# A change to a kernel

A Trainium2 kernel in raw Bass for eight cores. Each change is traced through the code before it is run; then its result is given, and at the end why.

## The inputs

The reference program's inputs, by name, type and shape, before any split over the cores:

~~~text
x: float32 [16, 128, 256]
ctx_512: float32 [16, 128, 64]
L0_xattn_Wc: float32 [256, 256]
L0_xattn_bc: float32 [256]
L0_ffn_gate_w: float32 [8, 256]
L0_ffn_w1: float32 [8, 256, 176]
L0_ffn_w3: float32 [8, 256, 176]
L0_ffn_w2: float32 [8, 176, 256]
L0_ffn_sw1: float32 [256, 352]
L0_ffn_sw3: float32 [256, 352]
L0_ffn_sw2: float32 [352, 256]
L1_ffn_router_w: float32 [256, 32]
L1_ffn_router_bias: float32 [32]
L1_ffn_w_gate: float32 [32, 256, 128]
L1_ffn_w_up: float32 [32, 256, 128]
L1_ffn_w_down: float32 [32, 128, 256]
L1_ffn_sw_gate: float32 [256, 256]
L1_ffn_sw_up: float32 [256, 256]
L1_ffn_sw_down: float32 [256, 256]
L2_xattn_Wq: float32 [256, 256]
L2_xattn_Wkv_expand: float32 [512, 64]
L2_xattn_Wout: float32 [256, 256]
L2_ffn_w_gate_up: float32 [2048, 256]
L2_ffn_w_proj: float32 [256, 1024]
L3_ffn_gate_w: float32 [8, 256]
L3_ffn_gate_bias: float32 [8]
L3_ffn_shared_gw: float32 [704, 256]
L3_ffn_shared_dw: float32 [256, 352]
L3_ffn_up_w: float32 [8, 352, 256]
L3_ffn_down_w: float32 [8, 256, 176]
~~~

## The kernel

This version passes the check below. Parts that the changes do not touch are left out, as marked.

~~~python
from collections import namedtuple
from contextlib import ExitStack
import numpy as np
import concourse.bass as bass
from concourse import mybir
from concourse.alu_op_type import AluOpType as ALU
F32 = mybir.dt.float32
F32R = mybir.dt.float32r
BF16 = mybir.dt.bfloat16
ACT = mybir.ActivationFunctionType
AX = mybir.AxisListType.X
CORES = 8
# ... lines 13 to 32 left out
        self.rows = 3 * d
        self.m = ng * (d + 1)
        self.nk = 4 if own_kv else 1
        self.scale = float(np.float32(1.0) / np.sqrt(np.float32(d)))
        self.unit, self.step = UNITS * index, step
ATT = {
    "A0": Attention("A0", 0, 16, 2, False, "x", False, 0, "A0", 0),
    "A1": Attention("A1", 1, 8, 4, False, "x", True, 2, "A1", 8),
    "A2": Attention("A2", 2, 16, 2, True, "q", False, None, "A2", 24),
    "A3": Attention("A3", 3, 8, 4, False, "x", True, 6, "A1", 32),
}
def order(ng):
    res = [("T", 0, 0), ("K", 3, 0), ("F", 0, 0), ("F", 0, 1), ("T", 1, 0), ("K", 1, 0)]
    res += [e for s in range(2, ng) for e in (("F", 0, s), ("K", 1, 0))] + [("F", 1, 0), ("R", 0, 0), ("K", 1, 0), ("F", 1, 1)]
    for n in range(UNITS):
        beside = [("F", 1, s) for s in range(2, ng)] + [("T", 2, 0)] if n == 0 else []
        beside += [("R", n + 1, 0)] if n + 1 < UNITS else []
        beside += [("F", n + 2, s) for s in range(ng)] + [("T", n + 3, 0)] if n + 2 < UNITS else []
        each = -(-len(beside) // ng)
        for s in range(ng):
            res += [("S", n, s)] + [e for e in beside[s * each:(s + 1) * each] if e[1] < UNITS]
            if s:
                res.append(("P", n, s - 1))
            elif n:
                res.append(("P", n - 1, ng - 1))
            if s == 1 and n:
                res.append(("O", n - 1, 0))
    return res + [("P", UNITS - 1, ng - 1), ("O", UNITS - 1, 0)]
def with_others(stages, others, start, every=1):
    res = []
    for i, e in enumerate(stages):
        j, odd = divmod(i - start, every)
        res += [e] + ([others[j]] if odd == 0 and 0 <= j < len(others) else [])
    return res
def with_quant(stages, chunks, start):
    if not chunks:
        return stages
    n = len(chunks) + 3
    at = [start + round(j * (len(stages) - 1 - start) / n) for j in range(n)]
    res = []
    for i, e in enumerate(stages):
        res.append(e)
        for j in range(n):
            if at[j] == i:
                res += [(q, chunks[j - late], 0) for q, late in (("Qo", 3), ("Qk", 2), ("Qs", 1), ("Qw", 1), ("Qa", 0), ("Qg", 0))
                        if 0 <= j - late < len(chunks)]
    return res
N_GU = KD * 2 * 8 * P
TQ_G = 64
TQ_C = 512
N_TQ = (N_GU + 8 * D) // TQ_C
LOW_BY_DVE = range(4, 6)
H_START, H_EVERY, W_START = 12, 3, 32
TQ_F0, TQ_A1, TQ_F1 = 2, 5, 1
BEFORE_A2 = TQ_F0 + TQ_A1 + TQ_F1
ORDER = {"A0": with_others(with_others(order(2), [("H", i, 0) for i in range(4)] + [("L", 0, 0)] + [("H", i, 0) for i in LOW_BY_DVE],
                                       H_START, H_EVERY), [("W", i, 0) for i in LOW_BY_DVE], W_START, 2),
         "A1": with_others(with_quant(order(4), range(TQ_F0, TQ_F0 + TQ_A1), 4), [("M", 0, 0), ("M", 1, 0)], 8),
         "A2": with_quant(order(2), range(BEFORE_A2, N_TQ), 0), "A3": order(4)}
TURNED = {a: [e[:2] for e in ORDER[a] if e[0] in ("T", "R", "O", "Qs")] for a in ORDER}
EI = 176
SHARED = 2 * EI
HIDDEN = SHARED + 8 * EI
NB8 = -(-HIDDEN // P)
HPAD = NB8 * P
NB32 = 34
NBQ = 8
W_UP, W_DOWN, W_C = KD * P, 2 * KD * P, 2 * KD * P + D
class Experts:
    def __init__(self, blocks, step, w, stats, route):
        self.n, self.step, self.w, self.stats, self.route = blocks, step, w, stats, route
F0 = Experts(NB8, 0, 0, 1, 0)
F1 = Experts(NB32, NB8, NB8, 3, 1)
F2 = Experts(NBQ, NB8 + NB32, None, 5, None)
F3 = Experts(NB8, NB8 + NB32 + NBQ, NB8 + NB32, 7, 2)
FFN = {"F0": F0, "F1": F1, "F2": F2, "F3": F3}
NW = 2 * NB8 + NB32
# ... lines 110 to 121 stand in the diff
LW_C = sum(LIN_N[k] * LIN_K[k] for k in LIN_N)
TURNS = ["wc", "F0", "F1", "wq", "wout", "F2", "F3"]
TURN_LN = {"F0": 1, "F1": 3, "wq": 4, "F2": 5, "F3": 7}
PRODUCTS = ["wc", "F0", "F1", "wq", "wout", "F3"]
ROUTER = {"F0": "gate0", "F1": "router1", "F3": "gate3"}
FIRST_TILE_EARLY = ("F1", "F3")
KEYS1_AT = 3
KEYS2_AT = 4
KEYS2_UNITS = range(KEYS2_AT + 4, KEYS2_AT + 4 + 3 * UNITS, 3)
SEMAPHORES = (
    "ld_x0 ld_x1 ld_c ld_b ld_lw st_out0 st_out1 const ident mask pad lwh lwl chain "
    "bn ag ve rs ep "
    "ln_xn ln_t ln_hi ln_lo ln_mm ln_out wcb "
    "re wgt wts wtt wtk sel sw "
    "kx kt k2 vu kv_t kv_hi kv_lo kv_mm kv_out ku_hi ku ku_t k2own "
    "axn qh qhi qlo tq q1 f mx rq q2 st ex pv ot tb rd on o qpad "
    "w0 w1 w2 w3 whi wlo wlo_dve gate gu sil mul wb ah al dn ones sq ss ms rms acc "
    "ld_q0 ld_q1 group q_w q_g q_a q_sum q_s q_k q_d q_r q_out"
).split()
Semaphores = namedtuple("Semaphores", SEMAPHORES)
QUANT_AT = {F0: (range(KEYS1_AT, KEYS1_AT + 2 * TQ_F0, 2), 0),
            F1: (range(KEYS2_UNITS[-1] + 3, KEYS2_UNITS[-1] + 3 + 4 * TQ_F1, 4), TQ_F0 + TQ_A1)}
QUANT_STEPS = (("Qa", 0), ("Qg", 2), ("Qs", 2), ("Qw", 3), ("Qk", 3), ("Qd", 4), ("Qo", 5))
def ge(eng, semaphore, value):
    if value > 0:
        eng.wait_ge(semaphore, value)
def build(nc, x, ctx, lw, bias_c, bias_r, bias_g, wb, qw, out):
    stack = ExitStack()
    with stack:
        def sb(name, shape, dt=F32, where=stack):
            return where.enter_context(nc.sbuf_tensor(name, shape, dt))
        X = sb("X", [P, NT, D])
        CTX = sb("CTX", [P, NT, CD])
        XN = sb("XN", [P, NT, D])
        AO = sb("AO", [P, NT, D])
        XT = sb("XT", [P, 2, KD, T], F32R)
        LW = sb("LW", [P, 2, LW_C], F32R)
        WS = sb("WS", [P, RAW, W_C])
        WH = sb("WH", [P, RING, W_C], F32R)
        WL = sb("WL", [P, RING, W_C], F32R)
        IDENT = sb("IDENT", [P, P])
        GROUP = sb("GROUP", [P, P], BF16)
        IDENTR = sb("IDENTR", [P, P], F32R)
        MQ = sb("MQ", [P, 4 * P], F32R)
        MK = sb("MK", [P, 4 * P], F32R)
        ONES = sb("ONES", [P, 2])
        ONE_SILU = sb("ONE_SILU", [P, 2])
        BC = sb("BC", [P, D])
        BR = sb("BR", [P, 32])
        BG = sb("BG", [P, 8])
        ST6 = sb("ST6", [P, NT, 6])
        MV = sb("MV", [P, NT, 2])
        VE = sb("VE", [P, NT])
        RS = sb("RS", [P, NT])
        HALF = sb("HALF", [P, NT])
        LG = sb("LG", [P, NT, 32])
        WTS = sb("WTS", [P, NT, 2 * HALF_E], F32R)
        WT = sb("WT", [2 * HALF_E, T], F32R)
        SEL8 = sb("SEL8", [2 * HALF_E, HPAD], F32R)
        SEL32 = sb("SEL32", [2 * HALF_E, HALF_E], F32R)
        RT = [sb(f"RT{i}", [P, NT, 32]) for i in range(3)]
        R8 = [sb(f"R8_{i}", [P, NT, 8]) for i in range(6)]
        R1 = sb("R1", [P, NT])
        RI = sb("RI", [P, NT])
        RD = sb("RD", [P, 2, 16])
        ON = sb("ON", [P, 2, P])
        QX = sb("QX", [P, UNITS, BANK], F32R)
        KS1 = {"A1": sb("KS1_A1", [P, UNITS, 4 * P], F32R)}
        VU = {"A1": sb("VU_A1", [P, UNITS, 4, 36])}
        WQ = sb("WQ", [P, N_GU + NBQ * D], F32R)
        KU = sb("KU", [P, 2, BANK], F32R)
        KK = sb("KK", [P, NT, D])
        KX = KU[:, 0]
        XTC = KU[0:CD, 1].rearrange("p (h t) -> p h t", h=2)
        with ExitStack() as first_keys:
            KS1["A0"] = sb("KS1_A0", [P, UNITS, 2 * P], F32R, first_keys)
            VU["A0"] = sb("VU_A0", [P, UNITS, 2, 34], F32, first_keys)
# ... lines 199 to 215 left out
        S = Semaphores(*(stack.enter_context(nc.semaphore(n)) for n in SEMAPHORES))
# ... lines 217 to 229 left out
        def routed_at(f, i):
            return max(0, i - 2) + {F0: 0, F1: NB8 - 2, F2: 0, F3: NB8 + NB32 - 4}[f]
        def routed(f):
            return f in (F0, F1, F3)
        def down_bank(f, t):
            return B[5][:, bass.ts(t, D)] if f is F1 else B[6 + t][:, 0:D]
# ... lines 236 to 259 left out
        def _(sp):
# ... lines 261 to 276 left out
            for idx in range(RAW, NW):
# ... lines 278 to 282 left out
                for c in range(2, N_TQ):
                    before = c - 2
                    if before < TQ_F0:
                        after = QUANT_AT[F0][0][before] + 3 + AHEAD + RAW
                    elif before < TQ_F0 + TQ_A1:
                        after = F0.n - 1 + AHEAD + RAW
                    elif before < BEFORE_A2:
                        after = F1.w + QUANT_AT[F1][0][before - TQ_F0 - TQ_A1] + 3 + AHEAD + RAW
                    else:
                        after = F1.w + F1.n - 1 + AHEAD + RAW
# ... lines 293 to 300 left out
        def _(pool):
# ... lines 302 to 362 left out
            def split_low(idx):
                pool.wait_ge(S.whi, idx + 1)
                nc.gpsimd.tensor_tensor(WL[:, idx % RING], WS[:, idx % RAW], WH[:, idx % RING].bitcast(F32),
# ... lines 366 to 396 left out
            def early(f):
                for i in range(EARLY):
                    split_low(f.w + AHEAD + i)
            def experts(f):
                for i in range(f.n):
                    ahead = f.w + i + AHEAD
                    if FIRST_SPLIT <= ahead < NW and not (f is not F0 and i < EARLY):
                        split_low(ahead)
                    if f is F1:
# ... lines 406 to 461 left out
        def _(act):
            def split_high(idx):
                act.wait_ge(WSEM[idx % RAW], 16 * (idx // RAW + 1))
                if idx >= RING:
                    act.wait_ge(S.dn, step_of(idx - RING) + 1)
                nc.scalar.copy(WH[:, idx % RING], WS[:, idx % RAW]).then_inc(S.whi, 1)
# ... lines 468 to 514 left out
                    if stage == "T":
                        act.wait_ge(S.tq, u0 + 1)
                        if n >= 2:
                            act.wait_ge(S.f, q0 - a.ng)
                        nc.scalar.copy(QXT1[:, n % 2], B[4 + TURNED[a.name].index(("T", n)) % 2][:]).then_inc(S.q1, 1)
                        if n + 1 < UNITS:
                            query_high(a, xbase, n + 1)
                    if stage == "R":
                        act.wait_ge(S.rq, u0 + 1)
                        if n >= 2:
                            act.wait_ge(S.st, q0 - a.ng)
                        nc.scalar.copy(QXT2[:, n % 2], B[4 + TURNED[a.name].index(("R", n)) % 2][:]).then_inc(S.q2, 1)
                    if stage == "S":
                        act.wait_ge(S.st, q0 + s + 1)
                        ge(act, S.pv, q0 + s - 3)
                        nc.scalar.activation(EX[:, (q0 + s) % 4], B[2 + s % 2][:], ACT.Exp, scale=a.scale).then_inc(S.ex, 1)
                    if stage == "P" and s == a.ng - 1:
                        act.wait_ge(S.pv, q0 + a.ng)
                        if n >= 2:
                            act.wait_ge(S.tb, u0 - 1)
                        nc.scalar.copy(OT[0:a.m, n % 2], B[6 + n % 2][0:a.m]).then_inc(S.ot, 1)
                    quant(stage, n)
                    if stage == "H":
                        split_high(n)
                    if stage == "L":
                        act.wait_ge(S.ld_lw, 16)
                        nc.scalar.copy(LW[:, 0], LWRAW[:]).then_inc(S.lwh, 1)
                    if stage == "M":
                        act.wait_ge(S.mask, 2)
                        nc.scalar.copy((MQ, MK)[n][:], (KK, AO)[n][:].rearrange("p t d -> p (t d)")).then_inc(S.mask, 1)
            def exponentials(f):
                if f is F0:
                    act.wait_ge(S.re, 1)
                    nc.scalar.activation(R8[1][:], R8[0][:], ACT.Exp).then_inc(S.ep, 1)
                else:
                    act.wait_ge(S.ln_out, out_at("F1" if f is F1 else "F3") + 1)
                    n = 32 if f is F1 else 8
                    nc.scalar.activation((RT if f is F1 else R8)[0][:], LG[:, :, 0:n], ACT.Exp).then_inc(S.ep, 1)
            def own_keys(at):
                if at == 0:
                    act.wait_ge(S.kv_t, 1)
                    nc.scalar.copy(XTC[:, 0], B[6][0:CD, 0:T]).then_inc(S.kv_hi, 1)
                if at == 3:
                    a = ATT["A2"]
                    act.wait_ge(S.vu, 3)
                    for t in range(NT):
                        act.wait_ge(S.kv_mm, t + 1)
                        of_v = B[6 + t][:, D:].rearrange("p (u g j d) -> p u g j d", u=2, g=a.ng, j=4)
                        for u in range(2):
                            for g in range(a.ng):
                                c = g * (a.d + 1)
                                nc.scalar.copy(VU["A2"][:, 2 * t + u, 4 * g:4 * g + 4, c:c + a.d], of_v[:, u, g])
                        nc.scalar.copy(KK[:, t], B[6 + t][:, 0:D]).then_inc(S.kv_out, 1)
                if at + KEYS2_AT - 4 in KEYS2_UNITS:
                    n = KEYS2_UNITS.index(at + KEYS2_AT - 4)
                    act.wait_ge(S.ku_t, n + 1)
                    act.wait_ge(S.pad, 3)
                    a = ATT["A2"]
                    for g in range(a.ng):
                        row = slice(g * a.slot, (g + 1) * a.slot)
                        last = nc.scalar.copy(KS2[row, n, :, g], B[6 + n % 2][row].rearrange("p (j k) -> p j k", j=4))
                    last.then_inc(S.k2own, 1)
            def experts(f):
                def silu(i):
                    n = f.step + i
                    act.wait_ge(S.gate, n + 1)
                    ge(act, S.mul, n - 2)
                    nc.scalar.activation(SIL[:, n % 3], B[n % 2][:, 0:T], ACT.Silu).then_inc(S.sil, 1)
                def hidden_high(i):
                    n = f.step + i
                    act.wait_ge(S.mul, n + 1)
                    if f is F2:
                        ge(act, S.ss, i - 1)
                        nc.scalar.activation(SQ[:, i % 2], hidden(n), ACT.Square).then_inc(S.sq, 1)
                    ge(act, S.dn, n - 2)
                    nc.scalar.copy(AH[:, n % 3], hidden(n)).then_inc(S.ah, 1)
                def token_weights():
                    act.wait_ge(S.wtt, f.route + 1)
# ... lines 593 to 611 stand in the diff
            act.wait_ge(S.ident, 1)
            nc.scalar.copy(IDENTR[:], IDENT[:]).then_inc(S.ident, 1)
            attention(ATT["A0"], 0)
            high("wc")
            high("F0")
            exponentials(F0)
            experts(F0)
            early(F1)
            attention(ATT["A1"], UNITS)
            high("F1")
            exponentials(F1)
            experts(F1)
            high("wq")
            early(F3)
            attention(ATT["A2"])
            first_silu()
            high("wout")
            high("F2")
            experts(F2)
            attention(ATT["A3"], 2 * UNITS)
            high("F3")
            exponentials(F3)
            experts(F3)
        @block.vector
        def _(dve):
            linked = [0]
            def link(ins):
                ins.then_inc(S.chain, 1)
                linked[0] += 1
                dve.wait_ge(S.chain, linked[0])
            def stats(k, t):
                n = NT * k + t
                nc.vector.bn_stats(ST6[:, t], X[:, t]).then_inc(S.bn, 1)
                dve.wait_ge(S.bn, n + 1)
                nc.vector.bn_aggr(MV[:, t], ST6[:, t]).then_inc(S.ag, 1)
                dve.wait_ge(S.ag, n + 1)
                nc.vector.tensor_scalar(VE[:, t:t + 1], MV[:, t, 1:2], LN_EPS, None, ALU.add).then_inc(S.ve, 1)
            def normalise(k, t, cols, signal):
                dve.wait_ge(S.rs, NT * k + t + 1)
                nc.vector.tensor_scalar(XN[:, t, cols], X[:, t, cols], MV[:, t, 0:1], RS[:, t:t + 1],
                                        ALU.subtract, ALU.mult).then_inc(signal, 1)
            def keys(name):
                a, j = ATT[name], key_index(name)
                kx = KX.rearrange("p (c s) -> p c s", s=a.slot)
                of_ctx = CTX[:].rearrange("p b (c d) -> p (b c) d", d=a.d)
                dve.wait_ge(S.ld_c, 16)
                ge(dve, S.kt, j)
                nc.vector.memset(kx[:, :, a.rows:].bitcast(F32), -1.0)
                nc.vector.tensor_copy(kx[:, :, a.d:2 * a.d], of_ctx)
                link(nc.vector.tensor_copy(kx[:, :, 0:a.d], of_ctx))
                nc.vector.tensor_tensor(kx[:, :, 2 * a.d:3 * a.d], of_ctx, kx[:, :, 0:a.d].bitcast(F32),
                                        ALU.subtract).then_inc(S.kx, 1)
            def turn(name):
                if name in TURN_LN and name not in FIRST_TILE_EARLY:
                    for t in range(NT):
                        normalise(TURN_LN[name], t, slice(0, D), S.ln_xn)
                for t in range(NT):
                    if name in FIRST_TILE_EARLY and t:
                        normalise(TURN_LN[name], t, slice(0, D), S.ln_xn)
                    dve.wait_ge(S.ln_hi, turn_at(name) + t + 1)
                    hi = XT[:, 0, :, tokens(t)]
                    nc.vector.tensor_tensor(XT[:, 1, :, tokens(t)], turn_bank(name, t)[:, 0:D].rearrange("p (c q) -> p c q", c=KD),
                                            hi.bitcast(F32), ALU.subtract).then_inc(S.ln_lo, 1)
            def product(name, stats_of=None):
                for t in range(NT):
                    dve.wait_ge(S.ln_mm, mm_at(name) + t + 1)
                    got = B[2 + t][:, 0:D]
                    if name == "wq":
                        nc.vector.tensor_copy(AO[:, t], got).then_inc(S.ln_out, 1)
                        continue
                    if name == "wc":
                        dve.wait_ge(S.wcb, t + 1)
                    nc.vector.tensor_tensor(X[:, t], got, X[:, t], ALU.add).then_inc(S.ln_out, 1)
                    dve.wait_ge(S.ln_out, out_at(name) + t + 1)
                    stats(stats_of, t)
            def logits(f):
                name = {F0: "F0", F1: "F1", F3: "F3"}[f]
# ... lines 689 to 692 left out
                nc.vector.tensor_scalar(LG[:, :, 0:n], got, 1.0 if f is F0 else -1.0, None, ALU.mult).then_inc(S.ln_out, 1)
                if f is F0:
# ... lines 695 to 714 left out
            def route_of_8(f, part):
                r0, r1, r5 = R8[0][:], R8[1][:], R8[5][:]
                soft = f is F0
# ... lines 718 to 740 left out
            def weights_in_two(v, at, n):
                high, low = WTS[:, :, at:at + n], WTS[:, :, HALF_E + at:HALF_E + at + n]
                link(nc.vector.tensor_copy(high, v))
                nc.vector.tensor_tensor(low, v, high.bitcast(F32), ALU.subtract).then_inc(S.wgt, 1)
# ... lines 745 to 812 left out
                    dve.wait_ge(S.q_w, c + 1)
                    nc.vector.tensor_tensor(QS[:, k], QK[:, k], QW[:, k], ALU.subtract).then_inc(S.q_d, 1)
                    dve.wait_ge(S.q_d, c + 1)
                    nc.vector.tensor_tensor(QK[:, k], QW[:, k], QS[:, k], ALU.add).then_inc(S.q_r, 1)
            def attention(a, to_stats=None):
                dve.wait_ge(S.qpad, a.index + 1)
                for n in range(2):
                    queries(a, n)
                on = a.index // 2 * UNITS
                for stage, n, s in ORDER[a.name]:
                    u0, q0 = a.unit + n, a.step + n * a.ng
                    if stage == "F":
                        dve.wait_ge(S.f, q0 + s + 1)
                        maxima = slots(QX[:, n], a)[:, :, :, a.rows]
                        jn = 4 // a.ng
                        of_step = B[s % 2][:].rearrange("p (j g k) -> p j g k", j=jn, g=a.ng)
                        maxima = maxima[:, s * jn:(s + 1) * jn]
                        nc.vector.tensor_reduce(maxima, of_step, AX, ALU.max).then_inc(S.mx, 1)
                        if n < 2 and s == a.ng - 1:
                            queries(a, n + 2)
                    if stage == "O":
                        b, cols = n // 2, bass.ts(n % 2, P)
                        if a.to_x and n == 2:
                            dve.wait_ge(S.qhi, a.unit + 2)
                            normalise(to_stats, 0, slice(0, D), S.ln_xn)
                        dve.wait_ge(S.tb, u0 + 1)
                        bank = B[4 + TURNED[a.name].index(("O", n)) % 2]
                        got = bank[:, 0:4 * a.m].rearrange("p (j g c) -> p j g c", j=4, g=a.ng)
                        rd = RD[:, n % 2, 0:4 * a.ng].rearrange("p (j g) -> p j g", j=4)
                        nc.vector.reciprocal(rd, got[:, :, :, a.d]).then_inc(S.rd, 1)
                        dve.wait_ge(S.rd, u0 + 1)
                        dst = ON[:, n % 2] if a.to_x else AO[:, b, cols]
                        done = nc.vector.tensor_tensor(heads(dst, a), got[:, :, :, 0:a.d],
                                                       rd.unsqueeze(3).to_broadcast([P, 4, a.ng, a.d]), ALU.mult)
                        if a.to_x:
                            done.then_inc(S.on, 1)
                            dve.wait_ge(S.on, on + n + 1)
                            done = nc.vector.tensor_tensor(X[:, b, cols], X[:, b, cols], ON[:, n % 2], ALU.add)
                        done.then_inc(S.o, 1)
                        if a.to_x and n % 2:
                            dve.wait_ge(S.o, u0 + 1)
                            stats(to_stats, b)
                    if stage in ("Qs", "Qk"):
                        quant(stage, n, B[4 + TURNED[a.name].index(("Qs", n)) % 2])
                    if stage == "W":
                        dve.wait_ge(S.whi, n + 1)
                        nc.vector.tensor_tensor(WL[:, n % RING], WS[:, n % RAW], WH[:, n % RING].bitcast(F32),
                                                ALU.subtract).then_inc(S.wlo_dve, 1)
            def own_keys():
                dve.wait_ge(S.kv_hi, 1)
                nc.vector.tensor_tensor(XTC[:, 1], B[6][0:CD, 0:T], XTC[:, 0].bitcast(F32), ALU.subtract).then_inc(S.kv_lo, 1)
            def experts(f, to_stats=None):
                def weigh(i):
                    n = f.step + i
                    dve.wait_ge(S.sil, n + 1)
                    dve.wait_ge(S.wb, routed_at(f, i) + 1)
                    nc.vector.tensor_tensor(SIL[:, n % 3], B[4][:, 0:T], SIL[:, n % 3], ALU.mult).then_inc(S.sw, 1)
                def mul(i):
                    n = f.step + i
                    if routed(f) and i >= 2:
                        weigh(i)
                        dve.wait_ge(S.sw, routed_at(f, i) + 1)
                    else:
                        dve.wait_ge(S.sil, n + 1)
                    dve.wait_ge(S.gu, n + 1)
                    ge(dve, S.al, n - 1)
                    nc.vector.tensor_tensor(hidden(n), B[2 + n % 2][:, 0:T], SIL[:, n % 3], ALU.mult).then_inc(S.mul, 1)
                def low(i):
                    n = f.step + i
                    dve.wait_ge(S.ah, n + 1)
                    ge(dve, S.dn, n - 2)
                    nc.vector.tensor_tensor(AL[:, n % 3], hidden(n), AH[:, n % 3].bitcast(F32), ALU.subtract).then_inc(S.al, 1)
                def route(part):
                    if f is F1:
                        route_of_32(f, part)
                    elif f is not F2:
                        route_of_8(f, part)
# ... lines 890 to 912 stand in the diff
                    for t in range(NT):
                        nc.vector.tensor_scalar(R1[:, t:t + 1], B[4 + t][:, 0:1], 1.0 / (f.n * P), RMS_EPS,
                                                ALU.mult, ALU.add).then_inc(S.ms, 1)
                for t in range(NT):
                    at = NT * (F0, F1, F2, F3).index(f) + t
                    if f is F2:
                        dve.wait_ge(S.rms, t + 1)
                        done = nc.vector.scalar_tensor_tensor(out=X[:, t], in0=B[6 + t][:, 0:D], scalar=RI[:, t:t + 1],
                                                              in1=X[:, t], op0=ALU.mult, op1=ALU.add)
                    else:
                        done = nc.vector.tensor_tensor(X[:, t], down_bank(f, t), X[:, t], ALU.add)
                    done.then_inc(S.acc, 1)
                    if to_stats:
                        dve.wait_ge(S.acc, at + 1)
                        stats(to_stats, t)
            nc.vector.memset(XT[:, 0].bitcast(F32), 1.0)
            nc.vector.memset(ONES[:], 1.0).then_inc(S.ones, 1)
            for t in range(NT):
                dve.wait_ge((S.ld_x0, S.ld_x1)[t], 16)
                stats(0, t)
                if t == 0:
                    keys("A0")
            attention(ATT["A0"])
            turn("wc")
            product("wc", 1)
            turn("F0")
            experts(F0, 2)
            attention(ATT["A1"], 3)
            turn("F1")
            experts(F1, 4)
            turn("wq")
            product("wq")
            attention(ATT["A2"])
            turn("wout")
            product("wout", 5)
            turn("F2")
            experts(F2, 6)
            attention(ATT["A3"], 7)
            turn("F3")
            experts(F3)
        @block.tensor
        def _(pe):
            def three(res, l_hi, l_lo, r_hi, r_lo, first=True, last=True, halves=False):
                nc.tensor.matmul(res, l_hi, r_hi, start=first, stop=False, skip_group_check=halves)
                nc.tensor.matmul(res, l_hi, r_lo, start=False, stop=False, skip_group_check=halves)
                return nc.tensor.matmul(res, l_lo, r_hi, start=False, stop=last, skip_group_check=halves)
            def keep_clock(n, bank, by, of):
                for _ in range(n):
                    nc.tensor.matmul(bank[:, 0:of.shape[1]], by, of, start=True, stop=True)
            def keys(name, bank):
                j = key_index(name)
                pe.wait_ge(S.kx, j + 1)
                for n in range(UNITS):
                    last = nc.tensor.transpose(bank[:, tokens(n)], KX[:, tokens(n)].bitcast(F32), IDENT[:])
                last.then_inc(S.kt, 1)
            def turn(name):
                for t in range(NT):
                    if name not in ("wc", "wout") and t == (name in FIRST_TILE_EARLY):
                        keep_clock(IDLE_TURN[name], B[1], IDENTR[:], KS1["A0" if name == "F0" else "A1"][:, 0])
                    if name in TURN_LN:
                        pe.wait_ge(S.ln_xn, xn_at(name) + t + 1)
                        src = XN
                    else:
                        a = ATT["A0" if name == "wc" else "A2"]
                        pe.wait_ge(S.o, a.unit + 2 * t + 2)
                        src = AO
                    for c in range(KD):
                        last = nc.tensor.transpose(turn_bank(name, t)[:, tokens(c)], src[:, t, tokens(c)], IDENT[:])
                    last.then_inc(S.ln_t, 1)
                    if name in FFN and (t == 0 or name == "F2"):
                        keep_clock(2, B[1], IDENTR[:], KS1["A0" if name == "F0" else "A1"][:, 0])
            def router(name):
                n, at = LIN_N[ROUTER[name]], LIN_AT[ROUTER[name]]
                for t in range(NT):
                    res = B[5][:, bass.ts(t, n)]
                    for part in range(2):
                        pe.wait_ge((S.ln_hi, S.ln_lo)[part], turn_at(name) + t + 1)
# ... lines 990 to 1011 left out
            def attention(a):
# ... lines 1013 to 1058 left out
                for stage, n, s in ORDER[a.name]:
# ... lines 1060 to 1063 left out
                    elif stage == "F":
                        for_maxima(n, s)
                    elif stage == "R":
                        pe.wait_ge(S.mx, a.step + (n + 1) * a.ng)
                        queries("R", n, S.rq)
                    elif stage == "S":
# ... lines 1070 to 1073 left out
                    elif stage == "P":
                        values(n, s)
                    elif stage == "Qs":
                        quant(n, turned("Qs", n))
                    elif stage == "K":
                        keep_clock(n, B[3], IDENTR[:], KS1["A1" if a.index else "A0"][:, 0])
                    elif stage == "O":
# ... lines 1081 to 1093 left out
                    for t in range(NT):
                        three(B[6 + t][:], XTC[:, 0, tokens(t)], XTC[:, 1, tokens(t)], LW[0:CD, 0, w],
                              LW[0:CD, 1, w]).then_inc(S.kv_mm, 1)
                if at + KEYS2_AT - 3 in KEYS2_UNITS:
                    n = KEYS2_UNITS.index(at + KEYS2_AT - 3)
                    pe.wait_ge(S.ku, n + 1)
                    pe.wait_ge(S.kv_out, NT)
                    ge(pe, S.k2own, n - 1)
                    for j in range(4):
                        last = nc.tensor.transpose(B[6 + n % 2][:, tokens(j)], KU[:, n % 2, tokens(j)].bitcast(F32), IDENT[:])
                    last.then_inc(S.ku_t, 1)
            def experts(name):
                f = FFN[name]
                def gate_up(i):
                    n = f.step + i
                    if f is F2:
                        pe.wait_ge(S.q_out, N_TQ)
                    else:
                        pe.wait_ge(*low_done(f.w + i))
                        k = (f.w + i) % RING
                    ge(pe, S.sil, n - 1)
                    if i == 0 and f is not F2:
                        router(name)
                    for bank, side, signal in ((B[n % 2], 0, S.gate), (B[2 + n % 2], 1, S.gu)):
                        if side == 1 and routed(f) and i > TURN_AT:
                            weights_to_hidden(i if i > TURN_AT + 1 else TURN_AT)
                        if side == 1:
                            ge(pe, S.al, n - 1)
                        for part in range(2):
                            if i == 0 and side == 0:
                                pe.wait_ge((S.ln_hi, S.ln_lo)[part], turn_at(name) + NT)
                            for c in range(KD):
                                x, first, final = XT[:, part, c], part == 0 and c == 0, part == 1 and c == KD - 1
                                if f is F2:
                                    w = WQ[:, bass.ts((2 * c + side) * NBQ + i, P)]
                                    last = nc.tensor.matmul(bank[:, 0:T], w, x, start=first, stop=final)
                                    continue
                                at = bass.ds(side * W_UP + c * P, P)
                                last = nc.tensor.matmul(bank[:, 0:T], WH[:, k, at], x, start=first, stop=final)
                                if part == 0:
                                    nc.tensor.matmul(bank[:, 0:T], WL[:, k, at], x, start=False, stop=False)
                        last.then_inc(signal, 1)
                def weights_turned():
                    pe.wait_ge(S.wgt, f.route + 1)
                    for t in range(NT):
                        last = nc.tensor.transpose(B[4][0:2 * HALF_E, tokens(t)], WTS[:, t].bitcast(F32), IDENT[:])
                    last.then_inc(S.wtt, 1)
                def weights_to_hidden(i):
                    if i == 2:
                        pe.wait_ge(S.wtk, f.route + 1)
                        pe.wait_ge(S.sel, 4)
                    ge(pe, S.sw, routed_at(f, i))
                    whose = SEL32[:, i - 2:i - 1].to_broadcast([2 * HALF_E, P]) if f is F1 else SEL8[:, bass.ts(i, P)]
                    nc.tensor.matmul(B[4][:, 0:T], whose, WT[:], start=True, stop=True).then_inc(S.wb, 1)
                def down(i):
                    n = f.step + i
                    pe.wait_ge(S.al, n + 1)
                    if f is F1 and i == 0:
                        pe.wait_ge(S.ln_out, out_at("F1") + 1)
                    for t in range(NT):
                        hi, lo = AH[:, n % 3, tokens(t)], AL[:, n % 3, tokens(t)]
                        if f is F2:
                            res, w = B[6 + t][:, 0:D], WQ[:, bass.ds(N_GU + i * D, D)]
                            nc.tensor.matmul(res, hi, w, start=i == 0, stop=False)
                            last = nc.tensor.matmul(res, lo, w, start=False, stop=i == f.n - 1)
                            continue
                        k = (f.w + i) % RING
                        w_hi, w_lo = WH[:, k, W_DOWN:], WL[:, k, W_DOWN:]
                        last = three(down_bank(f, t), hi, lo, w_hi, w_lo, i == 0 and (f is not F1 or t == 0), i == f.n - 1, f is F1)
                    last.then_inc(S.dn, 1)
                def squares(i):
                    pe.wait_ge(S.sq, i + 1)
                    for t in range(NT):
                        last = nc.tensor.matmul(B[4 + t][:, 0:2], SQ[:, i % 2, tokens(t)], ONES[:], start=i == 0, stop=i == f.n - 1)
                    last.then_inc(S.ss, 1)
                if f is F2:
                    keep_clock(2, B[1], IDENTR[:], KS1["A1"][:, 0])
                for i in range(f.n + LAG):
                    if i < f.n:
                        gate_up(i)
                    if routed(f) and i == TURN_AT + 1:
# ... lines 1175 to 1186 stand in the diff
                        if stage == "Qs":
                            if f is F0:
                                pe.wait_ge(S.k2, 2)
                            else:
                                pe.wait_ge(S.k2own, UNITS)
                            ge(pe, S.q_s, c)
                            quant(c, B[5 if f is F0 else 6])
                    if f is F1:
                        own_keys(i - KEYS2_AT)
            pe.wait_ge(S.ones, 1)
            of_ones = XT[:, 0].rearrange("p c t -> p (c t)")
            keep_clock(IDLE_START, B[1], XT[:, 0, 0, 0:P], of_ones)
            pe.wait_ge(S.ident, 2)
            keys("A0", B[0])
            keep_clock(IDLE_KEYS, B[1], XT[:, 0, 0, 0:P], of_ones)
            attention(ATT["A0"])
            turn("wc")
            product("wc")
            turn("F0")
            experts("F0")
            keep_clock(IDLE_ATT, B[1], IDENTR[:], KS1["A1"][:, 0])
            attention(ATT["A1"])
            turn("F1")
            experts("F1")
            turn("wq")
            product("wq")
            pe.wait_ge(S.mask, 4)
            attention(ATT["A2"])
            turn("wout")
            product("wout")
            turn("F2")
            experts("F2")
            keep_clock(IDLE_ATT, B[1], IDENTR[:], KS1["A1"][:, 0])
            attention(ATT["A3"])
            turn("F3")
            experts("F3")
def _tiles(w):
    return w.reshape(-1, P, w.shape[1]).transpose(1, 0, 2)
def _blocks(gate, up, down):
    n = -(-gate.shape[1] // P)
    res = np.zeros((n, P, W_C), np.float32)
    def padded(w):
        full = np.zeros((n * P, D), np.float32)
        full[:w.shape[0]] = w
        return full
    for at, w in ((0, gate), (W_UP, up)):
        sides = padded(w.T).reshape(n, P, KD, P)
        res[:, :, at:at + KD * P] = sides.transpose(0, 3, 2, 1).reshape(n, P, KD * P)
    res[:, :, W_DOWN:] = padded(down).reshape(n, P, D)
    return res
def _wide(w):
    return w.transpose(1, 0, 2).reshape(D, -1)
def layout(i):
    lin = {"gate0": i["L0_ffn_gate_w"].T, "wc": i["L0_xattn_Wc"].T, "router1": i["L1_ffn_router_w"],
           "wq": i["L2_xattn_Wq"].T, "wkv": i["L2_xattn_Wkv_expand"].T, "wout": i["L2_xattn_Wout"].T,
           "gate3": i["L3_ffn_gate_w"].T}
    lw = np.zeros((P, LW_C), np.float32)
    for k, w in lin.items():
        c, n = LIN_AT[k], LIN_N[k] * LIN_K[k]
        if k == "wkv":
            lw[0:CD, c:c + n] = w
        else:
            lw[:, c:c + n] = _tiles(w).reshape(P, n)
    cat = np.concatenate
    w0 = _blocks(cat([i["L0_ffn_sw1"], _wide(i["L0_ffn_w1"])], 1), cat([i["L0_ffn_sw3"], _wide(i["L0_ffn_w3"])], 1),
                 cat([i["L0_ffn_sw2"], i["L0_ffn_w2"].reshape(-1, D)]))
    w1 = _blocks(cat([i["L1_ffn_sw_gate"], _wide(i["L1_ffn_w_gate"])], 1), cat([i["L1_ffn_sw_up"], _wide(i["L1_ffn_w_up"])], 1),
                 cat([i["L1_ffn_sw_down"], i["L1_ffn_w_down"].reshape(-1, D)]))
    e3, s3 = i["L3_ffn_up_w"].transpose(0, 2, 1), i["L3_ffn_shared_gw"].T
    w3 = _blocks(cat([s3[:, SHARED:], _wide(e3[:, :, 0:EI])], 1), cat([s3[:, 0:SHARED], _wide(e3[:, :, EI:])], 1),
                 cat([i["L3_ffn_shared_dw"].T, i["L3_ffn_down_w"].transpose(0, 2, 1).reshape(-1, D)]))
    qw = cat([_tiles(i["L2_ffn_w_gate_up"].T).reshape(P, -1), _tiles(i["L2_ffn_w_proj"].T).reshape(P, -1)], 1)
    return {"lw": lw, "bias_c": i["L0_xattn_bc"], "bias_r": i["L1_ffn_router_bias"], "bias_g": i["L3_ffn_gate_bias"],
            "wb": cat([w0, w1, w3]), "qw": qw}
def kernel(**inputs):
    import concourse.bacc as _bacc
    from concourse.bass_utils import run_bass_kernel_spmd as _run
# ... lines 1264 to 1273 left out
~~~

## The check

Each version is built for the chip and then run in the instruction-level simulator with its race detector on. The run must end, and the outputs must be finite and agree with the reference within bounds. A version can fail by a data race, a semaphore race, a deadlock, NaN or inf, wrong values, a read of memory that it has not written, or a refusal by the build. The simulator fills memory that was never written with NaN and refuses most reads of bytes that still belong to an earlier tile.

## Change 1, to the kernel above

~~~diff
--- before.py
+++ after.py
@@ -110,12 +110,12 @@
 IDLE_START, IDLE_KEYS, IDLE_ATT = 9, 3, 18
 IDLE_TURN = {"F0": 13, "F1": 6, "wq": 13, "F2": 13, "F3": 6}
 RAW, RING = 4, 8
-LAG = 3
+LAG = 2
 AHEAD = RING - LAG - 1
 HALF_E = 32
 TURN_AT = 3
 FIRST_SPLIT = 6
-EARLY = 4
+EARLY = RING - AHEAD
 LIN_N = {"gate0": 8, "wc": 256, "router1": 32, "wq": 256, "wkv": 512, "wout": 256, "gate3": 8}
 LIN_K = {k: 1 if k == "wkv" else KD for k in LIN_N}
 LIN_AT = {k: sum(LIN_N[j] * LIN_K[j] for j in list(LIN_N)[:i]) for i, k in enumerate(LIN_N)}
@@ -593,19 +593,17 @@
                     nc.scalar.copy(WT[:], B[4][0:2 * HALF_E, 0:T]).then_inc(S.wtk, 1)
                 for i in range(f.n):
                     silu(i)
-                    if routed(f) and i == TURN_AT:
+                    if routed(f) and i == 2:
                         token_weights()
-                    if i >= 1:
-                        hidden_high(i - 1)
                     if routed(f) and FIRST_SPLIT <= f.w + i + AHEAD < NW and not (f is not F0 and i < EARLY):
                         split_high(f.w + i + AHEAD)
+                    hidden_high(i)
                     if f is F0 and i == KEYS1_AT:
                         keys("A1", B[5])
                     for stage, c in quant_stages(f, i):
                         quant(stage, c)
                     if f is F1:
                         own_keys(i - KEYS2_AT)
-                hidden_high(f.n - 1)
             def early(f):
                 for i in range(EARLY):
                     split_high(f.w + AHEAD + i)
@@ -890,23 +888,20 @@
                 route(0)
                 for i in range(f.n):
                     mul(i)
+                    low(i)
                     if i == 0:
                         route(1)
                         if f is F1:
                             route(2)
-                    elif not (routed(f) and i == 2):
-                        low(i - 1)
                     if i == 1 and routed(f):
                         for part in range(3, 6) if f is F1 else (2,):
                             route(part)
-                        low(1)
                     if f is F1 and i == KEYS2_AT:
                         own_keys()
                     if f is F0 and i == KEYS1_AT - 1:
                         keys("A1")
                     for stage, c in quant_stages(f, i):
                         quant(stage, c, B[5 if f is F0 else 6])
-                low(f.n - 1)
                 dve.wait_ge(S.dn, f.step + f.n)
                 if f is F2:
                     dve.wait_ge(S.ss, f.n)
@@ -1175,12 +1170,13 @@
                         weights_to_hidden(i)
                     if f is F2 and i >= LAG:
                         squares(i - LAG)
-                    if i >= LAG and not (routed(f) and i == TURN_AT + 1):
+                    if i >= LAG:
                         down(i - LAG)
                     if routed(f) and i == TURN_AT:
-                        down(i + 1 - LAG)
                         weights_turned()
                         weights_to_hidden(2)
+                    if routed(f) and i == TURN_AT + 1:
+                        weights_to_hidden(i)
                     if f is F0 and i == KEYS1_AT:
                         keys("A1", B[5])
                     for stage, c in quant_stages(f, i):
~~~

### Trace

1. The hunks in order.
   - Constants: `LAG` goes 3→2, so `AHEAD = RING - LAG - 1` goes 4→5. `EARLY` is now `RING - AHEAD` = 3 (was 4). These set WH/WL ring indices (8 slots) and the PE's down lag.
   - ACT `experts`: `token_weights()` moves from i==3 to i==2. `split_high` now stands before `hidden_high(i)`, which was `hidden_high(i - 1)`, and the tail call is gone. Touches B[4], WT, AH, S.wtt, S.wtk, S.mul, S.ah, S.dn.
   - DVE `experts`: `low(i)` follows `mul(i)` at once, and the special cases and the tail go. Touches AL, S.ah, S.al.
   - PE `experts`: `down(i - LAG)` has no exception, `down(i + 1 - LAG)` at i==3 goes, and a block `if routed(f) and i == TURN_AT + 1: weights_to_hidden(i)` is added after the turn block. The added block touches B[4], S.wb, S.sw.

2. Split coverage. Stage "H" splits indices 0..5. In F0 the ACT loop splits i+5 once that is ≥ `FIRST_SPLIT` = 6, so i=1 gives 6, i=2 gives 7, and the last trip gives F0.n+4 = F1.w+4. `early(F1)` gives F1.w+5..F1.w+7, and F1 skips i<3, whose indices are exactly those; i=3 gives F1.w+8. There is no gap and no repeat. Pool's printed `early` and `experts` use the same constants and conditions, so WL follows WH.

3. Can the ring waits lock? At ACT trip i=3, `split_high(8)` waits `S.dn >= 1`. The PE issues `down(0)` at i=2, after `gate_up(2)`; it needs `S.al >= 1`. DVE `low(0)` follows `mul(0)` and needs `S.ah >= 1`, which ACT gives in trip 0 by `hidden_high(0)` after `mul(0)`. In a middle trip i, the split waits for step i-3, whose `down` the PE issues at i-1; that needs `low(i-3)`, long past. `early(F1)` waits on F0's last three downs, which need only finished ACT trips. No cycle appears here.

4. Does moving `token_weights` to ACT trip 2 lock? ACT does `silu(2)`, then waits `S.wtt`, given by `weights_turned` at PE i=3. PE `gate_up(3)` needs `S.sil >= 2` and `S.al >= 2`; `low(1)` follows `mul(1)` and needs `hidden_high(1)` from ACT trip 1. `down(1)` at i=3 needs `S.al >= 2`, also met. `S.wgt` comes from the route parts on DVE at i=1, after `low(1)`; the route bodies are partly left out. ACT then copies WT and raises `S.wtk`, PE issues `weights_to_hidden(2)`, DVE `weigh(2)` and `mul(2)` run, and ACT `hidden_high(2)` follows. This closes as well.

5. AH and AL slots are n % 3. `hidden_high(n)` and `low(n)` still wait `S.dn >= n-2`, meaning down(n-3) is done, and the PE issues that at i=n-1. `gate_up(n)` waits `S.al >= n-1`, meaning low(n-2), which lies behind hidden_high(n-2). For F2, `hidden_high(i)` waits `S.ss >= i-1`, from `squares(i-2)`, now issued at PE trip i after `gate_up(i)`; that needs `low(i-2)` only. Satisfied.

6. How often is each `weights_to_hidden` called on the PE? Inside `gate_up` stands `weights_to_hidden(i if i > TURN_AT + 1 else TURN_AT)` for i > 3: trip 4 calls it for 3, trip 5 for 5, and so on. After `gate_up(i)` the loop already holds `if routed(f) and i == TURN_AT + 1:`, whose body is the first context line of the hunk, `weights_to_hidden(i)`. That line carries no minus sign, and the hunk counts (12 old, 13 new) agree with it staying. The added block has the same condition. So trip 4 emits block 3, block 4, `down(2)`, then block 4 again.

7. What does the second call wait for? It runs `ge(pe, S.sw, routed_at(f, i))`. For F0, `routed_at(F0, 4)` = max(0, 2) + 0 = 2, so both calls wait `S.sw >= 2`, which is `weigh(2)` and `weigh(3)`. The first call meets that, writes B[4][:, 0:T] and makes `S.wb` 3 (blocks 2, 3, 4). The second has only `down(2)` in front, waiting `S.al >= 3`, i.e. `low(2)`; its own `S.sw >= 2` is already true. It writes B[4] and makes `S.wb` 4.

8. Who uses B[4] at that time? DVE `weigh(4)` waits `S.sil >= 5` and `S.wb >= routed_at(F0, 4) + 1` = 3. The first copy satisfies this. It then reads `B[4][:, 0:T]` in its `tensor_tensor`. The second matmul waits for neither `weigh(4)` (that would be `S.sw >= 3`) nor any later DVE step, and `weigh(4)` does not wait for `S.wb >= 4`. Could `down(2)` order them? Its wait on `S.al >= 3` concerns a step DVE finished before `weigh(4)`, so no. The values written are equal, but the Trainium skill's PSUM page says a TensorE write and a VectorE read of one bank and quadrant at once raise a collision and give wrong data.

9. The count stays off by one. In trip 5, `weights_to_hidden(5)` waits `S.sw >= 3` and makes `S.wb` 5, while `weigh(5)` waits only `S.wb >= 4`, already met by the duplicate. So `weigh(5)` can read B[4] before or during block 5's write, possibly with block 4's token weights. Every later routed block is likewise one early, and F1 and F3 each add another extra increment. Nothing hangs from this: the waits are met sooner, and `S.sw` still rises once per `weigh`.

10. Weighing. The ring and lag rearrangement closes on the lines traced, and no cycle was found before F0's trip 4. The first fault met is the duplicated block-4 matmul against the DVE read of B[4], unordered on every schedule because no wait links the two, followed at once by the early `weigh(5)`. Wrong numbers could follow, but the unordered access in the bank comes first and the race detector would be expected to report it. The increments of `S.wb` come from one engine in program order, so the fault is in memory and not in the semaphore. The forecast is a data race on B[4].

Verdict before the run: it fails with a data race (chance of passing: 4 in 100).

### Result

The version failed with a data race.

~~~text
PsumBankConflict: PSUM bank conflict (core 0): DVE READ(B4) and the earlier PE WRITE(B4) both use PSUM bank 4, partitions 0-31, and nothing orders them: the earlier instruction is PE instruction #236 and engine DVE is only synchronized with PE instructions through #229.
Prior Instruction I-3346 :  PE Matmult wait:S[sw]>=2 out=[dt.float32@B4_set:[[512, 128], [1, 256]]] in=[dt.float32r@WT_set:[[256, 64], [1, 256]], dt.float32r@SEL8_set+512:[[1792, 64], [1, 128]]] start_tensor_calc=True stop_tensor_calc=True tile_size=(64, 128) tile_position=(0, 0)  update:S[wb]++1
Current Instruction I-1810 : DVE TensorTensor wait:S[wb]>=3 out=[dt.float32@SIL_set+256:[[768, 128], [1, 256]]] in=[dt.float32@B4_set:[[512, 128], [1, 256]], dt.float32@SIL_set+256:[[768, 128], [1, 256]]] op=AluOpType.mult  update:S[sw]++1
~~~

## Trying a fix

Steps 6 to 8 found this fault: PE instruction #236, waiting `S[sw]>=2`, is the second block-4 matmul into B4, and DVE's `S[wb]>=3` reaches only #229. The repair tried leaves one call; keeping the one after `down(2)` retains the change's new order.

~~~diff
--- before.py
+++ after.py
@@ -1167,6 +1167,4 @@
                     if i < f.n:
                         gate_up(i)
-                    if routed(f) and i == TURN_AT + 1:
-                        weights_to_hidden(i)
                     if f is F2 and i >= LAG:
                         squares(i - LAG)
~~~

One matmul per routed block makes `S.wb` match `routed_at` again, so `weigh(5)` waits for block 5, whose write still waits for `weigh(4)` through `S.sw`. The remaining call needs `weigh(3)`, and `down(2)` before it needs only `low(2)`, so no cycle is visible. The risk is a second fault in the shorter lag or in left-out lines, such as a ring or load wait; the printed waits make that less likely than a pass. Chance of passing: 87 in 100.

The patched version passed the check.

The pass confirms that one block-4 call, after `down(2)`, orders `weigh(4)` in the check; the patched version was not run on a chip. The patch cures the fault and adds no wait. It gives up issuing block 4 ahead of `down(2)`. Deleting the added pair instead is another place to mend, not tried here.

## Why change 1 failed

The deciding rule is in the message (nothing orders the two uses of the bank) and in the Trainium skill's PSUM page: a TensorE write beside a VectorE read of one bank and quadrant raises `PSUM_COLLISION` and mostly gives wrong read data, so on a chip `weigh(4)` could read wrong data if the two overlap (not run). Before the change, one call per block, held by `S.sw` until the previous `weigh`, protected `B[4]`.

The trace in hindsight. The forecast was right. Steps 6 to 8 decided it, and they hold.

Step 5 is too narrow in "that needs `low(i-2)` only": for F2, `gate_up(i)` also waits for `S.sil` to reach n-1 and `S.q_out` to reach `N_TQ`, and `squares(i-2)` waits for `S.sq` to reach i-1. These waits also close. Step 3 is likewise too narrow in "which need only finished ACT trips": each `down` waits for `S.al`, which DVE's `low` raises, and stands behind earlier PE work. No cycle follows from that.

Step 9 is loose in "Every later routed block is likewise one early", which its own next clause amends: the lead is one until F1's own duplicate, then two, and three after F3's. The early `weigh(5)` it names is not what the run reported; the patched version has one increment per block and lacks it.

Step 4 rested partly on left-out route bodies. The pass settles its deadlock doubt, and those of steps 3 and 5, for the check.

To carry over. When a change moves a call that writes a buffer read by another engine, such as a PSUM bank, and raises a counted semaphore, read the hunk's unchanged context for the old call, then count calls and increments per block against the reader's wait.
